# A change to a kernel

A Trainium2 kernel in Tile for eight cores. Each change is traced through the code before it is run; then its result is given, and at the end why.

## The inputs

From the reference program:

~~~python
kernel_name = 'mk_xattn_ffn_d1_seqx_r4_3b9cda'
~~~

The reference program's inputs, by name, type and shape, before any split over the cores:

~~~text
x: bfloat16 [8, 256, 512]
ctx_2048: bfloat16 [8, 256, 512]
mask_Bx1x2048_fk1: bfloat16 [8, 1, 512]
L0_xattn_Wq: bfloat16 [256, 256]
L0_xattn_bq: bfloat16 [256]
L0_xattn_Wk: bfloat16 [256, 256]
L0_xattn_bk: bfloat16 [256]
L0_xattn_Wv: bfloat16 [256, 256]
L0_xattn_bv: bfloat16 [256]
L0_ffn_router_w: bfloat16 [8, 512]
L0_ffn_shared_gate: bfloat16 [352, 512]
L0_ffn_shared_up: bfloat16 [352, 512]
L0_ffn_shared_down: bfloat16 [512, 352]
L0_ffn_w_gate: bfloat16 [8, 352, 512]
L0_ffn_w_up: bfloat16 [8, 352, 512]
L0_ffn_w_down: bfloat16 [8, 512, 352]
~~~

## The kernel

This version passes the check below.

~~~python
from contextlib import ExitStack
import concourse.bass as bass
import concourse.tile as tile
from concourse import mybir
from concourse.kernels.custom_comms.operand import get_peer_info
from concourse.libnrt import PhysicalAddress
from concourse.replica_groups import logical_to_physical_core_id
AF = mybir.ActivationFunctionType
ALU = mybir.AluOpType
F32 = mybir.dt.float32
BF = mybir.dt.bfloat16
ENG = mybir.EngineType
P = 128
C = 256
T = 512
H = 16
D = 16
E = 8
I = 352
CH = (0, 128, 224)
KC = (P, 96, P)
CAP = 64
def input_shard_spec():
    ax = ("core_a", "core_b", "hbm")
    return {
        "x": (ax, None, None),
        "ctx_2048": (ax, None, None),
        "mask_Bx1x2048_fk1": (ax, None, None),
    }
def kernel(tc, ins, outs):
    nc = tc.nc
    x = ins["x"][0]
    ctx = ins["ctx_2048"][0]
    mask = ins["mask_Bx1x2048_fk1"][0]
    out = outs[0]
    with ExitStack() as st:
        cst = st.enter_context(tc.sbuf_pool(name="cst", bufs=1))
        wp = st.enter_context(tc.sbuf_pool(name="wp", bufs=1))
        act = st.enter_context(tc.sbuf_pool(name="act", bufs=1))
        wk = st.enter_context(tc.sbuf_pool(name="wk", bufs=2))
        pw = st.enter_context(tc.sbuf_pool(name="pw", bufs=3))
        ps_s = st.enter_context(tc.psum_pool(name="ps_s", bufs=5))
        ps_o = st.enter_context(tc.psum_pool(name="ps_o", bufs=1))
        ps_m = st.enter_context(tc.psum_pool(name="ps_m", bufs=2))
        x_sb = act.tile([P, 2, T], BF, name="x_sb")
        c_sb = act.tile([P, 2, T], BF, name="c_sb")
        rows = cst.tile([1, 3 * C + T], BF, name="rows")
        par = cst.tile([1, 2, P], BF, name="par")
        colf = cst.tile([P, 10], F32, name="colf")
        bqp = cst.tile([P, 1], F32, name="bqp")
        okt = cst.tile([P, 86], F32, name="okt")
        okm = cst.tile([P, 1], BF, name="okm")
        bad = cst.tile([1, 1], mybir.dt.int32, name="bad")
        ones = cst.tile([P, P], BF, name="ones")
        rw_sb = cst.tile([E, T], BF, name="rw_sb")
        mhalf = cst.tile([P, 2], F32, name="mhalf")
        wT = {n: wp.tile([P, 2, C], BF, name="wT" + n) for n in "kqv"}
        qp = act.tile([P, 4, T], BF, name="qp")
        kp = act.tile([P, 2, T], BF, name="kp")
        va = act.tile([P, 4, H, 32], BF, name="va")
        qin = act.tile([P, 2, T], BF, name="qin")
        xin = act.tile([P, 4, 2, P], BF, name="xin")
        rw9 = cst.tile([P, 4, 9], BF, name="rw9")
        nsrw = cst.tile([P, E], F32, name="nsrw")
        warm = cst.tile([P, T], BF, name="warm")
        bvr = rows[:, 2 * C:3 * C]
        mrow = rows[:, 3 * C:3 * C + T]
        mTf = colf[:, 4:8]
        on2 = act.tile([P, 2, 4, 2, P], BF, name="on2")
        res = act.tile([P, 2, T], F32, name="res")
        osb = act.tile([P, 2, T], BF, name="osb")
        every = [act.tile([P, 7, T // n], BF, name=f"every{i}") for i, n in enumerate((1, 2, 2))]
        wg = [wp.tile([P, 4, 2 * I], BF, name=f"wg{p}") for p in range(4)] + [wp.tile([P, 4, I], BF, name="wg4")]
        wu = [wp.tile([P, 4, 2 * I], BF, name=f"wu{p}") for p in range(4)] + [wp.tile([P, 4, I], BF, name="wu4")]
        wd = [wp.tile([P, 3, 2 * T], BF, name=f"wd{p}") for p in range(4)] + [wp.tile([P, 3, T], BF, name="wd4")]
        def load_w(p):
            if p == 4:
                sg, su, sd = ins["L0_ffn_shared_gate"], ins["L0_ffn_shared_up"], ins["L0_ffn_shared_down"]
            else:
                sg, su = (ins[n][2 * p:2 * p + 2].rearrange("e i h -> (e i) h") for n in ("L0_ffn_w_gate", "L0_ffn_w_up"))
                sd = ins["L0_ffn_w_down"][2 * p:2 * p + 2].rearrange("e h i -> (e h) i")
            nc.sync.dma_start_transpose(out=wg[p][:], in_=sg[:, :])
            nc.sync.dma_start_transpose(out=wu[p][:], in_=su[:, :])
            nc.sync.dma_start_transpose(out=wd[p][:, 0:2, :], in_=sd[:, 0:256])
            nc.sync.dma_start_transpose(out=wd[p][:, 2:3, :], in_=sd[:, 224:352])
        st.enter_context(tc.manual_schedule(engines={ENG.PE, ENG.Pool, ENG.SP, ENG.DVE, ENG.Activation}))
        nc.sync.dma_start(out=x_sb[:], in_=x.rearrange("(k p) t -> p k t", p=P))
        nc.scalar.dma_start(out=c_sb[:], in_=ctx.rearrange("(k p) t -> p k t", p=P))
        for n in "kqv":
            nc.sync.dma_start_transpose(out=wT[n][:], in_=ins["L0_xattn_W" + n][:, :])
        nc.scalar.dma_start(out=rw_sb[:], in_=ins["L0_ffn_router_w"][:, :])
        for p in (4, 0, 1, 2, 3):
            load_w(p)
        ident = cst.tile([P, P], BF, name="ident")
        triu = cst.tile([P, P], BF, name="triu")
        iot = cst.tile([P, E, CAP], BF, name="iot")
        nc.vector.memset(warm[:], 0.0)
        nc.vector.memset(ones[:], 1.0)
        nc.vector.memset(mhalf[:], -0.5)
        nc.vector.memset(rw9[:, :, 8:9], 1.0 / T)
        nc.vector.memset(par[:], 0.0)
        nc.vector.memset(okt[:], 1.0)
        nc.vector.memset(va[:], 0.0)
        for q in range(2):
            nc.vector.memset(par[:, q, :].rearrange("p (j q d) -> p j q d", q=2, d=D)[:, :, q, :], 1.0)
        nc.gpsimd.dma_start(out=rows[:, 0:C], in_=ins["L0_xattn_bk"].rearrange("(o c) -> o c", o=1))
        nc.gpsimd.dma_start(out=rows[:, C:2 * C], in_=ins["L0_xattn_bq"].rearrange("(o c) -> o c", o=1))
        nc.gpsimd.dma_start(out=mrow, in_=mask[:, :])
        nc.gpsimd.dma_start(out=bvr, in_=ins["L0_xattn_bv"].rearrange("(o c) -> o c", o=1))
        nc.gpsimd.memset(ident[:], 1.0)
        nc.gpsimd.affine_select(out=ident[:], in_=ident[:], pattern=[[-1, P]], base=0,
                                channel_multiplier=1, compare_op=ALU.is_equal, fill=0.0)
        s6 = wk.tile([P, 2, 6], F32, name="s6a")
        mva = wk.tile([P, 2, 2], F32, name="mva")
        rsa = wk.tile([P, 2], F32, name="rsa")
        for k in range(2):
            nc.vector.bn_stats(out=s6[:, k, :], in_=x_sb[:, k, :])
        for k in range(2):
            nc.vector.bn_aggr(out=mva[:, k, :], in_=s6[:, k, :])
        nc.vector.tensor_scalar(out=rsa[:].unsqueeze(2), in0=mva[:, :, 1:2], scalar1=1e-5, scalar2=None, op0=ALU.add)
        nc.gpsimd.tensor_tensor(out=rsa[:], in0=rsa[:], in1=mhalf[:], op=ALU.pow)
        nc.gpsimd.memset(triu[:], 1.0)
        nc.gpsimd.affine_select(out=triu[:], in_=triu[:], pattern=[[1, P]], base=0,
                                channel_multiplier=-1, compare_op=ALU.is_ge, fill=0.0)
        nc.gpsimd.iota(iot[:], pattern=[[0, E], [1, CAP]], base=1, channel_multiplier=0,
                       allow_small_or_imprecise_dtypes=True)
        for ev in every:
            nc.gpsimd.memset(ev[:], 0.0)
        PRO, ATT, TAIL = range(3)
        phase = [PRO, 0]
        def mt(shape, dt):
            phase[1] += 1
            if phase[0] == ATT or phase[0] == TAIL and phase[1] % 7 >= 5:
                return ps_m.tile(shape, dt, name="m")
            return ps_s.tile(shape, dt, name="s")
        def evac(dst, src, n):
            if phase[0] == TAIL and n % 2 == 0:
                nc.scalar.copy(out=dst, in_=src)
            else:
                nc.vector.tensor_copy(dst, src)
        def dummy(n, w=T):
            pt = mt([P, T], F32)
            for _ in range(n):
                nc.tensor.matmul(pt[:, 0:w], lhsT=warm[:, 0:P], rhs=warm[:, 0:w], start=True, stop=True)
        def cols():
            pt = mt([P, T], F32)
            srcs = [rows[:, n * P:(n + 1) * P] for n in range(4)] + [mrow[:, n * P:(n + 1) * P] for n in range(4)] + [par[:, q, :] for q in range(2)]
            for n, r in enumerate(srcs):
                nc.tensor.matmul(pt[:, n:n + 1], lhsT=r, rhs=ones[0:1, 0:1], start=True, stop=True)
            nc.vector.tensor_copy(colf[:], pt[:, 0:10])
            nc.vector.tensor_tensor(out=bqp[:], in0=colf[:, 2:3], in1=colf[:, 8:9], op=ALU.mult)
            nc.vector.tensor_tensor(out=okt[:, 80:84], in0=mTf, in1=mTf, op=ALU.mult)
            nc.vector.tensor_tensor(out=okt[:, 80:84], in0=okt[:, 80:84], in1=mTf, op=ALU.is_equal)
        def xtrans():
            pt = mt([P, 4, 2, P], BF)
            for m in range(2):
                for t4 in range(4):
                    nc.tensor.transpose(pt[:, t4, m, :], x_sb[:, m, t4 * P:(t4 + 1) * P], ident[:])
            nc.scalar.copy(out=xin[:], in_=pt[:])
        def proj(n, src, f):
            pt = mt([P, T], F32)
            for k in range(2):
                nc.tensor.matmul(pt[:], lhsT=wT[n][:, k, f * P:(f + 1) * P], rhs=src[:, k, :], start=(k == 0), stop=(k == 1))
            return pt
        def projk(f):
            pt = proj("k", c_sb, f)
            nc.vector.tensor_scalar(out=kp[:, f, :], in0=pt[:], scalar1=colf[:, f:f + 1], scalar2=None, op0=ALU.add)
        def projq(f):
            pt = proj("q", qin, f)
            for q in range(2):
                if f == 0 and q == 0:
                    nc.scalar.activation(out=qp[:, 0, :], in_=pt[:], func=AF.Identity, scale=colf[:, 8:9], bias=bqp[:])
                else:
                    nc.vector.tensor_scalar(out=qp[:, 2 * f + q, :], in0=pt[:], scalar1=colf[:, 2 + f:3 + f],
                                            scalar2=colf[:, 8 + q:9 + q], op0=ALU.add, op1=ALU.mult)
        def vproj(sc):
            pt = mt([P, T], F32)
            for k in range(2):
                nc.tensor.matmul(pt[:, 0:C], lhsT=c_sb[:, k, sc * P:(sc + 1) * P], rhs=wT["v"][:, k, :],
                                 start=(k == 0), stop=False)
            nc.tensor.matmul(pt[:, 0:C], lhsT=ones[0:1, :], rhs=bvr, start=False, stop=True)
            nc.vector.tensor_scalar(out=va[:, sc, :, 0:16], in0=pt[:, 0:C].rearrange("p (h d) -> p h d", d=D),
                                    scalar1=mTf[:, sc:sc + 1], scalar2=None, op0=ALU.mult)
            nc.vector.tensor_copy(va[:, sc, :, 16:17], mTf[:, sc:sc + 1].unsqueeze(2).to_broadcast([P, H, 1]))
        def rwprep():
            rps = mt([P, 4, E], BF)
            for k in range(4):
                nc.tensor.transpose(rps[:, k, :], rw_sb[:, k * P:(k + 1) * P], ident[0:E, 0:E])
            nc.vector.tensor_copy(rw9[:, :, 0:E], rps[:])
        def rwsum():
            pt = mt([P, T], F32)
            for k in range(4):
                nc.tensor.matmul(pt[:, 0:E], lhsT=ones[:], rhs=rw9[:, k, 0:E], start=(k == 0), stop=(k == 3))
            nc.vector.tensor_scalar(out=nsrw[:], in0=pt[:, 0:E], scalar1=-1.0, scalar2=None, op0=ALU.mult)
        pes, ots = {}, {}
        ahead = []
        def busy(n):
            if not ahead:
                ahead.append(ps_s.tile([P, T], F32, name="s"))
            for _ in range(n):
                nc.tensor.matmul(ahead[0][:], lhsT=warm[:, 0:P], rhs=warm[:], start=True, stop=True)
        def scores(i):
            g, sc = divmod(i, 4)
            pe = pes[i] = pw.tile([P, 4, T], BF, name="pe")
            for j in range(4):
                sps = ahead.pop() if ahead else ps_s.tile([P, T], F32, name="s")
                nc.tensor.matmul(sps[:], lhsT=kp[32 * j:32 * j + 32, g // 2, sc * P:(sc + 1) * P],
                                 rhs=qp[32 * j:32 * j + 32, g, :], start=True, stop=True)
                nc.scalar.activation(out=pe[:, j, :], in_=sps[:], func=AF.Exp, scale=0.25)
        def av(i):
            g, sc = divmod(i, 4)
            f, q = divmod(g, 2)
            if sc == 0:
                ots[g] = ps_o.tile([P, 4, 4, 32], F32, name="o")
            ot, pe = ots[g], pes.pop(i)
            for j in range(4):
                for t4 in range(4):
                    nc.tensor.matmul(ot[:, t4, j, :], lhsT=pe[:, j, t4 * P:(t4 + 1) * P], rhs=va[:, sc, 8 * f + 2 * j + q, :],
                                     start=(sc == 0 and j == 0 and t4 == 0), stop=(sc == 3 and j == 3 and t4 == 3),
                                     skip_group_check=True)
            if sc == 3:
                rc = wk.tile([P, 4, 4, 1], F32, name="rc")
                of = wk.tile([P, 4, 4, D], F32, name="of")
                ok4 = okt[:, 16 * g:16 * g + 16].rearrange("p (k j o) -> p k j o", k=4, j=4)
                nc.vector.reciprocal(rc[:], ot[:, :, :, 16:17])
                nc.vector.tensor_tensor(out=rc[:], in0=rc[:], in1=mTf.unsqueeze(2).unsqueeze(3).to_broadcast([P, 4, 4, 1]), op=ALU.mult)
                nc.vector.tensor_tensor(out=of[:], in0=ot[:, :, :, 0:16], in1=rc[:].to_broadcast([P, 4, 4, D]), op=ALU.mult)
                nc.vector.tensor_scalar(out=ok4, in0=ot[:, :, :, 16:17], scalar1=1e-15, scalar2=None, op0=ALU.is_gt)
                nc.vector.scalar_tensor_tensor(out=ok4, in0=ot[:, :, :, 16:17], scalar=1e20, in1=ok4, op0=ALU.is_lt, op1=ALU.mult)
                hi, lo = (on2[:, n, :, f, :].rearrange("p k (j q d) -> p k j q d", q=2, d=D)[:, :, :, q, :] for n in range(2))
                nc.vector.tensor_copy(hi, of[:])
                nc.vector.tensor_tensor(out=lo, in0=of[:], in1=hi, op=ALU.subtract)
        def ffn_tile(m):
            lgs = wk.tile([P, 9], F32, name="lgs")
            lgm = wk.tile([P, E], F32, name="lgm")
            mx = wk.tile([P, 8], F32, name="mx")
            nm = wk.tile([P, 1], F32, name="nm")
            msk = wk.tile([P, E], BF, name="msk")
            pr = wk.tile([P, E], F32, name="pr")
            sm = wk.tile([P, 1], F32, name="sm")
            cbh = wk.tile([P, E], BF, name="cbh")
            posm = wk.tile([P, E], BF, name="posm")
            s6 = wk.tile([P, 6], F32, name="s6")
            mv = wk.tile([P, 2], F32, name="mv")
            rs = wk.tile([P, 1], F32, name="rs")
            rs1 = wk.tile([P, 1], F32, name="rs1")
            nmr = wk.tile([P, 1], F32, name="nmr")
            xb = wk.tile([P, T], BF, name="xb")
            xT = wk.tile([P, 4, P], BF, name="xT")
            oh = wk.tile([P, E, CAP], BF, name="oh")
            ohc = wk.tile([P, E, CAP], BF, name="ohc")
            ohT = wk.tile([P, 4, P], BF, name="ohT")
            xg = wk.tile([P, 4, E * CAP], BF, name="xg")
            ths = wk.tile([P, 3, P], F32, name="ths")
            hs = wk.tile([P, 3, P], BF, name="hs")
            ysb = wk.tile([P, 4, T], BF, name="ysb")
            st8 = {}
            def A():
                xa = st8["xa"] = mt([P, T], F32)
                lg = mt([P, T], F32)
                nc.tensor.matmul(xa[:], lhsT=ident[:], rhs=x_sb[:, m, :], start=True, stop=False, skip_group_check=True)
                for n in range(2):
                    for t4 in range(4):
                        nc.tensor.matmul(xa[:, t4 * P:(t4 + 1) * P], lhsT=on2[:, n, t4, m, :], rhs=ident[:], start=False,
                                         stop=(n == 1), skip_group_check=True)
                for n in range(3):
                    for t4 in range(4):
                        lhsT = xin[:, t4, m, :] if n == 0 else on2[:, n - 1, t4, m, :]
                        nc.tensor.matmul(lg[:, 0:9], lhsT=lhsT, rhs=rw9[:, t4, :], start=(n == 0 and t4 == 0), stop=(n == 2 and t4 == 3))
                nc.vector.bn_stats(out=s6[:], in_=xa[:])
                nc.vector.tensor_copy(lgs[:], lg[:, 0:9])
                nc.vector.bn_aggr(out=mv[:], in_=s6[:])
                nc.vector.scalar_tensor_tensor(out=lgm[:], in0=nsrw[:], scalar=lgs[:, 8:9], in1=lgs[:, 0:E], op0=ALU.mult, op1=ALU.add)
                nc.vector.tensor_scalar(out=rs[:], in0=mv[:, 1:2], scalar1=1e-5, scalar2=None, op0=ALU.add)
                nc.gpsimd.tensor_tensor(out=rs[:], in0=rs[:], in1=mhalf[:, 0:1], op=ALU.pow)
                nc.vector.max(out=mx[:], in_=lgm[:])
                nc.vector.tensor_scalar(out=msk[:], in0=lgm[:], scalar1=mx[:, 1:2], scalar2=None, op0=ALU.is_ge)
            def B():
                xa = st8["xa"]
                pp = mt([P, T], F32)
                nc.tensor.matmul(pp[:, 0:E], lhsT=triu[:], rhs=msk[:], start=True, stop=True)
                nc.vector.tensor_tensor(out=posm[:], in0=pp[:, 0:E], in1=msk[:], op=ALU.mult)
                nc.vector.tensor_tensor(out=oh[:], in0=iot[:], in1=posm[:].unsqueeze(2).to_broadcast([P, E, CAP]), op=ALU.is_equal)
                nc.vector.tensor_scalar(out=xb[:], in0=xa[:], scalar1=mv[:, 0:1], scalar2=rs[:], op0=ALU.subtract, op1=ALU.mult)
                nc.vector.tensor_scalar(out=rs1[:], in0=rs[:], scalar1=1.0, scalar2=None, op0=ALU.add)
                nc.vector.scalar_tensor_tensor(out=nmr[:], in0=mv[:, 0:1], scalar=-1.0, in1=rs[:], op0=ALU.mult, op1=ALU.mult)
                nc.vector.scalar_tensor_tensor(out=nm[:], in0=mx[:, 0:1], scalar=-1.0, in1=rs[:], op0=ALU.mult, op1=ALU.mult)
                if m:
                    nc.scalar.activation(out=res[:, m, :], in_=xa[:], func=AF.Identity, scale=rs1[:], bias=nmr[:])
                else:
                    nc.vector.tensor_scalar(out=res[:, m, :], in0=xa[:], scalar1=rs1[:], scalar2=nmr[:], op0=ALU.mult, op1=ALU.add)
            def C():
                xtp = mt([P, 4, P], BF)
                for t4 in range(4):
                    nc.tensor.transpose(xtp[:, t4, :], xb[:, t4 * P:(t4 + 1) * P], ident[:])
                evac(xT[:], xtp[:], 0)
            def G(n):
                for k in (2 * n, 2 * n + 1):
                    gx = mt([P, T], F32)
                    nc.tensor.matmul(gx[:], lhsT=xb[:, k * P:(k + 1) * P], rhs=oh[:].rearrange("p e c -> p (e c)"), start=True, stop=True)
                    evac(xg[:, k, :], gx[:], k + 1)
            def W():
                nc.vector.tensor_scalar(out=okt[:, 64 + 8 * m:72 + 8 * m], in0=posm[:], scalar1=float(CAP), scalar2=None, op0=ALU.is_le)
                nc.vector.reduce_sum(out=okt[:, 84 + m:85 + m], in_=msk[:], axis=mybir.AxisListType.X)
                nc.vector.tensor_scalar(out=okt[:, 84 + m:85 + m], in0=okt[:, 84 + m:85 + m], scalar1=2.0, scalar2=None, op0=ALU.is_equal)
                nc.scalar.activation(out=pr[:], in_=lgm[:], func=AF.Exp, bias=nm[:], scale=rs[:], accum_out=sm[:])
                nc.vector.reciprocal(sm[:], sm[:])
                nc.vector.scalar_tensor_tensor(out=cbh[:], in0=pr[:], scalar=sm[:], in1=msk[:], op0=ALU.mult, op1=ALU.mult)
                nc.vector.tensor_tensor(out=ohc[:], in0=oh[:], in1=cbh[:].unsqueeze(2).to_broadcast([P, E, CAP]), op=ALU.mult)
            def shared(w):
                dst = mt([P, 3, P], F32)
                for j in range(3):
                    for k in range(4):
                        nc.tensor.matmul(dst[:, j, :], lhsT=w[:, k, CH[j]:CH[j] + P], rhs=xT[:, k, :], start=(k == 0), stop=(k == 3))
                return dst
            def S1():
                gs = shared(wg[4])
                nc.scalar.activation(out=ths[:], in_=gs[:], func=AF.Tanh, scale=0.5)
            def S2():
                us = shared(wu[4])
                nc.vector.scalar_tensor_tensor(out=hs[:], in0=ths[:], scalar=1.0, in1=us[:], op0=ALU.add, op1=ALU.mult)
            def ex(e):
                p, h = divmod(e, 2)
                if h == 0:
                    st8[p] = wk.tile([P, 2, 3, CAP], BF, name="he")
                gu = mt([P, 2, 3, CAP], F32)
                for w_i, w in enumerate((wg[p], wu[p])):
                    for j in range(3):
                        for k in range(4):
                            nc.tensor.matmul(gu[:, w_i, j, :], lhsT=w[:, k, h * I + CH[j]:h * I + CH[j] + P],
                                             rhs=xg[:, k, e * CAP:(e + 1) * CAP], start=(k == 0), stop=(k == 3))
                th = wk.tile([P, 3, CAP], F32, name="th")
                nc.scalar.activation(out=th[:], in_=gu[:, 0], func=AF.Tanh, scale=0.5)
                nc.vector.scalar_tensor_tensor(out=st8[p][:, h], in0=th[:], scalar=1.0, in1=gu[:, 1], op0=ALU.add, op1=ALU.mult)
            def O():
                otp = mt([P, 4, P], BF)
                for p4 in range(4):
                    nc.tensor.transpose(otp[:, p4, :], ohc[:, 2 * p4:2 * p4 + 2, :].rearrange("p e c -> p (e c)"), ident[:])
                nc.vector.tensor_copy(ohT[:], otp[:])
            def dn(p):
                yp = mt([P, T], F32)
                for j in range(3):
                    for h in range(2):
                        nc.tensor.matmul(yp[h * 64:h * 64 + 64, :], lhsT=st8[p][0:KC[j], h, j, :],
                                         rhs=wd[p][0:KC[j], j, h * T:(h + 1) * T], start=(j == 0), stop=(j == 2))
                evac(ysb[:, p, :], yp[:], p + 1)
            def Z(c, n):
                acc = mt([P, T // n], F32)
                sl = slice(c * T // n, (c + 1) * T // n)
                for p in (0, 1, 2, 4, 3):
                    if p < 4:
                        nc.tensor.matmul(acc[:], lhsT=ohT[:, p, :], rhs=ysb[:, p, sl], start=(p == 0), stop=(p == 3))
                        continue
                    for j in range(3):
                        nc.tensor.matmul(acc[:], lhsT=hs[0:KC[j], j, :], rhs=wd[4][0:KC[j], j, sl], start=False, stop=False)
                nc.vector.scalar_tensor_tensor(out=osb[:, m, sl], in0=acc[:], scalar=0.5, in1=res[:, m, sl], op0=ALU.mult, op1=ALU.add)
            def general():
                A()
                B()
                C()
                S1()
                S2()
                rank = wk.tile([P, E], F32, name="rank")
                cmp = wk.tile([P, E], F32, name="cmp")
                yac = wk.tile([P, T], F32, name="yac")
                nc.vector.memset(rank[:], 0.0)
                for e in range(E):
                    nc.vector.tensor_scalar(out=cmp[:], in0=lgm[:], scalar1=lgm[:, e:e + 1], scalar2=None, op0=ALU.is_lt)
                    nc.vector.tensor_tensor(out=rank[:], in0=rank[:], in1=cmp[:], op=ALU.add)
                    if e < E - 1:
                        nc.vector.tensor_scalar(out=cmp[:, e + 1:E], in0=lgm[:, e + 1:E], scalar1=lgm[:, e:e + 1], scalar2=None, op0=ALU.is_equal)
                        nc.vector.tensor_tensor(out=rank[:, e + 1:E], in0=rank[:, e + 1:E], in1=cmp[:, e + 1:E], op=ALU.add)
                nc.vector.tensor_scalar(out=msk[:], in0=rank[:], scalar1=1.5, scalar2=None, op0=ALU.is_lt)
                nc.scalar.activation(out=pr[:], in_=lgm[:], func=AF.Exp, bias=nm[:], scale=rs[:], accum_out=sm[:])
                nc.vector.reciprocal(sm[:], sm[:])
                nc.vector.scalar_tensor_tensor(out=cbh[:], in0=pr[:], scalar=sm[:], in1=msk[:], op0=ALU.mult, op1=ALU.mult)
                nc.vector.tensor_copy(cmp[:], cbh[:])
                for e in range(E):
                    p, h = divmod(e, 2)
                    gd = mt([P, 3, P], F32)
                    ud = mt([P, 3, P], F32)
                    for dst, w in ((gd, wg[p]), (ud, wu[p])):
                        for j in range(3):
                            for k in range(4):
                                nc.tensor.matmul(dst[:, j, :], lhsT=w[:, k, h * I + CH[j]:h * I + CH[j] + P], rhs=xT[:, k, :],
                                                 start=(k == 0), stop=(k == 3))
                    td = wk.tile([P, 3, P], F32, name="td")
                    hd = wk.tile([P, 3, P], BF, name="hd")
                    nc.scalar.activation(out=td[:], in_=gd[:], func=AF.Tanh, scale=0.5)
                    nc.vector.scalar_tensor_tensor(out=hd[:], in0=td[:], scalar=1.0, in1=ud[:], op0=ALU.add, op1=ALU.mult)
                    yd = mt([P, T], F32)
                    for j in range(3):
                        nc.tensor.matmul(yd[:], lhsT=hd[0:KC[j], j, :], rhs=wd[p][0:KC[j], j, h * T:(h + 1) * T], start=(j == 0), stop=(j == 2))
                    if e:
                        nc.vector.scalar_tensor_tensor(out=yac[:], in0=yd[:], scalar=cmp[:, e:e + 1], in1=yac[:], op0=ALU.mult, op1=ALU.add)
                    else:
                        nc.vector.tensor_scalar(out=yac[:], in0=yd[:], scalar1=cmp[:, e:e + 1], scalar2=None, op0=ALU.mult)
                ysh = mt([P, T], F32)
                for j in range(3):
                    nc.tensor.matmul(ysh[:], lhsT=hs[0:KC[j], j, :], rhs=wd[4][0:KC[j], j, :], start=(j == 0), stop=(j == 2))
                nc.vector.tensor_tensor(out=yac[:], in0=yac[:], in1=ysh[:], op=ALU.add)
                nc.vector.scalar_tensor_tensor(out=res[:, m, :], in0=yac[:], scalar=0.5, in1=res[:, m, :], op0=ALU.mult, op1=ALU.add)
            def cancel():
                for t in (xT, xg, ths, hs, ysb, ohT):
                    nc.vector.memset(t[:], 0.0)
                for p in range(4):
                    if p in st8:
                        nc.vector.memset(st8[p][:], 0.0)
            table = dict(general=general, cancel=cancel, A=A, B=B, C=C, G0=lambda: G(0), G1=lambda: G(1), W=W, S1=S1, S2=S2, O=O, Z=lambda: Z(0, 1), Za=lambda: Z(0, 2), Zb=lambda: Z(1, 2))
            for e in range(E):
                table[f"e{e}"] = lambda e=e: ex(e)
            for p in range(4):
                table[f"d{p}"] = lambda p=p: dn(p)
            return table
        def send(cc, n, m, sl):
            for arm in tc.SwitchCoreId([ENG.Pool], n=128):
                rank = arm.logical % 8
                chip = [PhysicalAddress.from_phys(logical_to_physical_core_id(arm.logical - rank + r)) for r in range(8)]
                if rank:
                    to = get_peer_info(arm.pa, chip[0])
                    cc.remote_dma(every[n][:, rank - 1, :], osb[:, m, sl], remote_sem=cc.sems[n], pid=chip[0].pnc,
                                  routing_id=chip[0].rid, dma_engine_mask=to.peer_dma_mask)
                else:
                    cc.wait_entry_barrier(synchronizes=[])
                    masks = [get_peer_info(c, arm.pa).peer_dma_mask for c in chip[1:]]
                    cc.wait_inc(cc.sems[n], sum(k.bit_count() for k in masks), acquire=[every[n][:]])
            nc.scalar.dma_start(out=out[0, m * P:(m + 1) * P, sl], in_=osb[:, m, sl])
            nc.sync.dma_start(out=out[1:8, m * P:(m + 1) * P, sl].rearrange("r p f -> p r f"), in_=every[n][:])
        tiles = ffn_tile(0), ffn_tile(1)
        def safe():
            nc.vector.tensor_reduce(out=okm[:], in_=okt[:], op=ALU.min, axis=mybir.AxisListType.X)
            pt = mt([P, T], F32)
            nc.tensor.matmul(pt[0:1, 0:1], lhsT=okm[:], rhs=ones[:, 0:1], start=True, stop=True)
            nc.vector.tensor_scalar(out=bad[:], in0=pt[0:1, 0:1], scalar1=-1.0, scalar2=float(P), op0=ALU.mult, op1=ALU.add)
        def attention_general():
            vs = pw.tile([P, 4, T], BF, name="pe")
            for sc in range(4):
                pt = mt([P, T], F32)
                for k in range(2):
                    nc.tensor.matmul(pt[:, 0:C], lhsT=c_sb[:, k, sc * P:(sc + 1) * P], rhs=wT["v"][:, k, :], start=(k == 0), stop=False)
                nc.tensor.matmul(pt[:, 0:C], lhsT=ones[0:1, :], rhs=bvr, start=False, stop=True)
                nc.vector.tensor_copy(vs[:, sc, 0:C], pt[:, 0:C])
            big = pw.tile([P, 4, T], BF, name="pe")
            smb, mk, nb = (t[:] for t in (wk.tile([P, T], F32, name=f"gm{n}") for n in range(3)))
            pt = mt([P, T], F32)
            nc.tensor.matmul(pt[:], lhsT=ones[0:1, :], rhs=mrow, start=True, stop=True)
            nc.vector.tensor_copy(smb, pt[:])
            for t4 in range(4):
                nc.vector.tensor_scalar(out=mk, in0=smb, scalar1=mTf[:, t4:t4 + 1], scalar2=None, op0=ALU.mult)
                nc.vector.tensor_scalar(out=nb, in0=mk, scalar1=1.0, scalar2=1e6, op0=ALU.subtract, op1=ALU.mult)
                for h in range(H):
                    f, j, q = h // 8, h % 8 // 2, h % 2
                    dot = wk.tile([P, T], F32, name="dot")
                    gmx = wk.tile([P, 1], F32, name="gmx")
                    gsm = wk.tile([P, 1], F32, name="gsm")
                    gof = wk.tile([P, D], F32, name="gof")
                    pt = mt([P, T], F32)
                    nc.tensor.matmul(pt[:], lhsT=qp[32 * j:32 * j + 32, 2 * f + q, t4 * P:(t4 + 1) * P], rhs=kp[32 * j:32 * j + 32, f, :],
                                     start=True, stop=True)
                    nc.vector.scalar_tensor_tensor(out=dot[:], in0=pt[:], scalar=0.25, in1=mk, op0=ALU.mult, op1=ALU.mult)
                    nc.vector.tensor_tensor(out=dot[:], in0=dot[:], in1=nb, op=ALU.add)
                    nc.vector.reduce_max(out=gmx[:], in_=dot[:], axis=mybir.AxisListType.X)
                    nc.vector.tensor_scalar(out=gmx[:], in0=gmx[:], scalar1=-1.0, scalar2=None, op0=ALU.mult)
                    nc.scalar.activation(out=dot[:], in_=dot[:], func=AF.Exp, bias=gmx[:], accum_out=gsm[:])
                    nc.vector.tensor_tensor(out=big[:, 0, :], in0=dot[:], in1=mk, op=ALU.mult)
                    pT = mt([P, 4, P], BF)
                    for sc in range(4):
                        nc.tensor.transpose(pT[:, sc, :], big[:, 0, sc * P:(sc + 1) * P], ident[:])
                    nc.vector.tensor_copy(big[:, 1, :], pT[:].rearrange("p k t -> p (k t)"))
                    po = mt([P, T], F32)
                    for sc in range(4):
                        nc.tensor.matmul(po[:, 0:D], lhsT=big[:, 1, sc * P:(sc + 1) * P], rhs=vs[:, sc, D * h:D * h + D],
                                         start=(sc == 0), stop=(sc == 3))
                    nc.vector.reciprocal(gsm[:], gsm[:])
                    nc.vector.tensor_scalar(out=gof[:], in0=po[:, 0:D], scalar1=gsm[:], scalar2=None, op0=ALU.mult)
                    hi, lo = (on2[:, n, t4, f, 32 * j + 16 * q:32 * j + 16 * q + D] for n in range(2))
                    nc.vector.tensor_copy(hi, gof[:])
                    nc.vector.tensor_tensor(out=lo, in0=gof[:], in1=hi, op=ALU.subtract)
        def fallback():
            n_bad = nc.values_load(bad[0:1, 0:1], engines=(ENG.PE, ENG.Activation, ENG.DVE, ENG.Pool), min_val=0, max_val=P)
            with tc.If(n_bad > 0, preferred_fallthrough_block=True, label="slow"):
                attention_general()
                run("general.0")
                nc.vector.tensor_copy(osb[:, 0, :], res[:, 0, :])
                run("general.1 cancel.1")
        def hint():
            tc.mark_branch_hint_location("slow", hint="LikelyTaken", engines=(ENG.PE, ENG.Activation, ENG.DVE, ENG.Pool))
        def run(names):
            for name in names.split():
                {"safe": safe, "fallback": fallback, "hint": hint}.get(name, lambda: tiles[int(name[-1])][name[:-2]]())()
        dummy(8)
        cols()
        xtrans()
        for k in range(2):
            nc.vector.tensor_scalar(out=qin[:, k, :], in0=x_sb[:, k, :], scalar1=mva[:, k, 0:1], scalar2=rsa[:, k:k + 1],
                                    op0=ALU.subtract, op1=ALU.mult)
        projk(0)
        projq(0)
        scores(0)
        phase[0] = ATT
        vproj(0)
        def w(n):
            return lambda: busy(n)
        def fns(*names):
            return [lambda n=n: run(n) for n in names]
        pre = {0: [lambda: vproj(1)], 1: [lambda: vproj(2)], 2: [lambda: vproj(3)], 3: [w(1), rwsum], 4: [lambda: projk(1)],
               5: [lambda: projq(1)], 6: [w(1)], 7: [w(2)], 9: fns("B.0"), 10: [w(1)], 11: fns("G1.0"), 12: [w(1)],
               13: fns("O.0"), 14: fns("e2.0"), 15: fns("d0.0", "e3.0")}
        post = {0: [w(1)], 1: [w(1)], 2: [rwprep, w(1)], 3: [w(1)], 4: [w(1)], 5: [w(1)], 6: [w(1)], 8: fns("A.0"), 9: [w(2)],
                10: fns("G0.0"), 11: fns("C.0", "W.0"), 12: fns("e0.0"), 13: fns("e1.0")}
        for i in range(16):
            if i < 15:
                scores(i + 1)
            for fn in pre.get(i, ()):
                fn()
            av(i)
            for fn in post.get(i, ()):
                fn()
        phase[0] = TAIL
        run("S1.0 d1.0 A.1 S2.0 e4.0 e5.0 e6.0 B.1 d2.0 e7.0 G0.1 G1.1 C.1 d3.0 W.1 S1.1 e0.1 hint e1.1 Z.0 safe O.1 e2.1 d0.1 e3.1 fallback e4.1 d1.1 e5.1 e6.1 d2.1 e7.1 S2.1 d3.1 Za.1 Zb.1")
        with tc.collective(replica_groups=[list(range(8))], shared_outs=[e[:] for e in every], sems=3) as cc:
            send(cc, 0, 0, slice(0, T))
            send(cc, 1, 1, slice(0, T // 2))
            send(cc, 2, 1, slice(T // 2, T))
~~~

## The check

Each version is built for the chip and then run in the instruction-level simulator with its race detector on. The run must end, and the outputs must be finite and agree with the reference within bounds. A version can fail by a data race, a semaphore race, a deadlock, NaN or inf, wrong values, a read of memory that it has not written, or a refusal by the build. The simulator fills memory that was never written with NaN and refuses most reads of bytes that still belong to an earlier tile. Tile gives a tile its slot at its first write; tiles of one tag take their slots in the order in which the code first writes them, while other ready work may be reordered; a deadlock over slots is found when the kernel is built. The race detector takes semaphore waits and drains, with what follows from them, as order. Queue order serves between TensorE's matmuls and transposes, except in the row-tile case below; on another engine it does not order a compute instruction's write after an earlier compute instruction's read, whatever the distance. It also counts as data races, when nothing orders them, two engines on one PSUM bank and 32-partition quadrant, reads included; two matmuls from different row tiles of one tiling mode into one bank and quadrant; and two Pool instructions in which different Q7 cores both read or both write the same 16 partitions, the cores being counted from each operand's start partition. A wait on an engine's compute instruction covers its earlier compute instructions. Most reads of SBUF or PSUM bytes last written under another tensor's name are refused, padding included.

## Change 1, to the kernel above

~~~diff
--- before.py
+++ after.py
@@ -10,6 +10,7 @@
 F32 = mybir.dt.float32
 BF = mybir.dt.bfloat16
 ENG = mybir.EngineType
+IF_ENG = (ENG.PE, ENG.Activation, ENG.DVE, ENG.Pool)
 P = 128
 C = 256
 T = 512
@@ -476,15 +477,16 @@
                     hi, lo = (on2[:, n, t4, f, 32 * j + 16 * q:32 * j + 16 * q + D] for n in range(2))
                     nc.vector.tensor_copy(hi, gof[:])
                     nc.vector.tensor_tensor(out=lo, in0=gof[:], in1=hi, op=ALU.subtract)
+        def hint():
+            n_bad.append(nc.values_load(bad[0:1, 0:1], engines=IF_ENG, min_val=0, max_val=P))
+            tc.mark_branch_hint_location("slow", hint=n_bad[0], engines=IF_ENG)
+        n_bad = []
         def fallback():
-            n_bad = nc.values_load(bad[0:1, 0:1], engines=(ENG.PE, ENG.Activation, ENG.DVE, ENG.Pool), min_val=0, max_val=P)
-            with tc.If(n_bad > 0, preferred_fallthrough_block=True, label="slow"):
+            with tc.If(n_bad[0] > 0, preferred_fallthrough_block=True, label="slow"):
                 attention_general()
                 run("general.0")
                 nc.vector.tensor_copy(osb[:, 0, :], res[:, 0, :])
                 run("general.1 cancel.1")
-        def hint():
-            tc.mark_branch_hint_location("slow", hint="LikelyTaken", engines=(ENG.PE, ENG.Activation, ENG.DVE, ENG.Pool))
         def run(names):
             for name in names.split():
                 {"safe": safe, "fallback": fallback, "hint": hint}.get(name, lambda: tiles[int(name[-1])][name[:-2]]())()
@@ -517,7 +519,7 @@
             for fn in post.get(i, ()):
                 fn()
         phase[0] = TAIL
-        run("S1.0 d1.0 A.1 S2.0 e4.0 e5.0 e6.0 B.1 d2.0 e7.0 G0.1 G1.1 C.1 d3.0 W.1 S1.1 e0.1 hint e1.1 Z.0 safe O.1 e2.1 d0.1 e3.1 fallback e4.1 d1.1 e5.1 e6.1 d2.1 e7.1 S2.1 d3.1 Za.1 Zb.1")
+        run("S1.0 d1.0 A.1 S2.0 e4.0 e5.0 e6.0 B.1 d2.0 e7.0 G0.1 G1.1 C.1 d3.0 W.1 S1.1 e0.1 e1.1 Z.0 safe O.1 hint e2.1 d0.1 e3.1 e4.1 fallback d1.1 e5.1 e6.1 d2.1 e7.1 S2.1 d3.1 Za.1 Zb.1")
         with tc.collective(replica_groups=[list(range(8))], shared_outs=[e[:] for e in every], sems=3) as cc:
             send(cc, 0, 0, slice(0, T))
             send(cc, 1, 1, slice(0, T // 2))
~~~

### Trace

1. The diff, hunk by hunk.
 - Hunk 1 adds the constant `IF_ENG`, the same four engines that were listed inline before.
 - Hunk 2 moves `values_load(bad...)` out of `fallback` into `hint`, stores it in the list `n_bad`, and passes the value as `hint=n_bad[0]` in place of `"LikelyTaken"`. `fallback` tests `n_bad[0] > 0`.
 - Hunk 3 changes the tail order. `hint` moves from before `e1.1` to after `O.1`, and `fallback` moves from after `e3.1` to after `e4.1`. Touched by the second move: tile 1's expert tiles, tag `he` in pool `wk` (`bufs=2`), tag `th`, and the `mt` PSUM rotation.

2. Python names. Does `hint` see `n_bad` before it is bound? `n_bad = []` runs while the kernel body is traced, and `run("... hint ...")` comes much later. The string calls `hint` once, then `fallback`, so `n_bad[0]` exists and holds one value. That closes on the call order.

3. Who writes `bad` before the load? `safe` writes it: `nc.vector.tensor_scalar(out=bad[:], in0=pt[0:1, 0:1], ...)`. The new order is `safe O.1 hint`, so the write precedes the load in code. Tile derives the read-after-write wait on the four loading engines. The int32 [1,1] operand is the same as before. The register now lives across `e2.1 d0.1 e3.1 e4.1`, none of which loads another register. No stale value appears.

4. Do the `okt` inputs of `safe` still precede it? `W.0` and `W.1` run earlier and `safe` has not moved relative to them. Unchanged.

5. Now `e4.1` ahead of `fallback`. `ex(4)` gives p=2, h=0, so it runs `st8[p] = wk.tile([P, 2, 3, CAP], BF, name="he")`, and its first write is the DVE instruction `out=st8[p][:, h]`. The sequence of `he` tiles, with two slots:
 - Tile 0: p0 slot 0, p1 slot 1, p2 slot 0, p3 slot 1. Their last readers are `d0.0` to `d3.0`, and `d3.0` precedes `e0.1`. `cancel.0` is never called (`run("general.0")`, then `general.1 cancel.1`).
 - Tile 1: `e0.1` puts p0 in slot 0 and `e2.1` puts p1 in slot 1. `e4.1` needs a slot for p2, which must be p0's slot.

6. When is tile 1's p0 released? `d0.1` reads it, before `e4.1`. Is that its last access? `cancel` contains `for p in range(4): if p in st8: nc.vector.memset(st8[p][:], 0.0)`. `st8` is a dictionary from which nothing is popped, so key 0 is still there at `fallback`. At that moment the keys are "xa", 0, 1 and 2. Hence `cancel.1` accesses p0, p1 and p2, and p0's last accessor is the memset inside the `If`.

7. Same count for the earlier order. There `fallback` followed `e3.1`, so the keys were 0 and 1: two live `he` tiles in two slots, and `e4.1` took p0's slot after the memset. Moving `e4.1` ahead makes three tiles live over two slots.

8. Could reordering rescue it, by issuing the `If` before the p2 write? The block also memsets `st8[2]`, the very tile that `e4.1` first writes, so that memset must follow `e4.1`'s write. DVE is also listed in `manual_schedule`, and both instructions are on DVE. The p2 write needs p0's release; the release needs the `If`'s memset of p0; the `If` is one unit and follows the p2 write. That is a cycle on every schedule, independent of whether the branch would be taken at run time.

9. Remaining places. Tag `th`: each tile is written by ACT and read by the DVE instruction in the same `ex`; `cancel` does not name it, so two slots suffice. `gu` is consumed inside the same `ex`, so the changed place in the `mt` rotation leaves no PSUM tile open across the block. Values, had it been built: after a taken branch `xg` and `st8[2]` are zero, so `e5.1` would write (tanh 0 + 1)·0 = 0 and p2's contribution would vanish as intended. `hint` with a register value has no deciding line here; the Trainium skill does not say.

10. Ranking. The register-valued hint is an uncertain refusal at most. The `he` cycle is certain from the printed lines: three tiles kept alive by `cancel.1` over `bufs=2`. The forecast is a slot deadlock on the p2 tile of `e4.1`, found at build.

Verdict before the run: it deadlocks (chance of passing: 4 in 100).

### Result

The version deadlocked.

~~~text
concourse.bass_interp.DeadlockException: Deadlock detected!
Tile he_1474 (needed by I-1502, InstTensorScalarPtr from kernel.py::335) is waiting for a slot of tag 'he' (without tag= or offset=, a tile's tag is its name) of pool 'wk' (bufs=2); all of that tag's slots are held by he_1316, he_1409.
If the tiles on a line above must be live at the same time, raise bufs= for their tag or give some of them another tag.
Core 0, ins I-1503, BassTileConditionalBlock from kernel.py::485 deadlocked waiting for instruction I-1502, InstTensorScalarPtr from kernel.py::335 to complete in instruction I-1503
Core 0, ins I-4077, InstMatmult from kernel.py::345 deadlocked waiting for instruction I-4074, InstMemset from kernel.py::409 to complete in instruction I-4077
Core 0, ins I-4077, InstMatmult from kernel.py::345 deadlocked waiting for instruction I-4062, InstMatmult from kernel.py::401 to start in instruction I-4077
Core 0, ins I-4077, InstMatmult from kernel.py::345 deadlocked waiting for instruction I-1503, BassTileConditionalBlock from kernel.py::485 to start in instruction I-4077
Core 0, ins I-4078, InstMatmult from kernel.py::345 deadlocked waiting for instruction I-4074, InstMemset from kernel.py::409 to complete in instruction I-4078
Core 0, ins I-4078, InstMatmult from kernel.py::345 deadlocked waiting for instruction I-4062, InstMatmult from kernel.py::401 to start in instruction I-4078
Core 0, ins I-4078, InstMatmult from kernel.py::345 deadlocked waiting for instruction I-4077, InstMatmult from kernel.py::345 to start in instruction I-4078
Core 0, ins I-4079, InstMatmult from kernel.py::345 deadlocked waiting for instruction I-4078, InstMatmult from kernel.py::345 to start in instruction I-4079
Core 0, ins I-4079, InstMatmult from kernel.py::345 deadlocked waiting for instructio
~~~

## Why change 1 failed

Another version passed the same check. Against the failing version:

~~~diff
--- before.py
+++ after.py
@@ -345,6 +345,7 @@
                         nc.tensor.matmul(yp[h * 64:h * 64 + 64, :], lhsT=st8[p][0:KC[j], h, j, :],
                                          rhs=wd[p][0:KC[j], j, h * T:(h + 1) * T], start=(j == 0), stop=(j == 2))
                 evac(ysb[:, p, :], yp[:], p + 1)
+                del st8[p]
             def Z(c, n):
                 acc = mt([P, T // n], F32)
                 sl = slice(c * T // n, (c + 1) * T // n)
~~~

Moving `fallback` behind `e4.1` makes three `he` tiles live at once on tag `he` of pool `wk`, `bufs=2`. `e0.1`, `e2.1` and `e4.1` each create one with `st8[p] = wk.tile([P, 2, 3, CAP], BF, name="he")`. `cancel.1`, inside the `If`, runs `if p in st8: nc.vector.memset(st8[p][:], 0.0)`, and nothing drops a key, so it touches p0, p1 and p2.

The first write of p2's tile (I-1502, waiting as he_1474) needs p0's slot. That slot is freed only after p0's last access, a memset in the conditional block. The block, I-1503, must follow I-1502, because it also memsets p2's tile. The message names this pair and shows both slots held by he_1316 and he_1409, likely p0 and p1. The deciding rule, that a slot is freed after the tile's last accessor, comes from Tile's release rule; the message shows the resulting cycle.

The repair's `del st8[p]` at the end of `dn` removes key 0 in `d0.1`, so `cancel.1` clears only p1 and p2, and p0's last reader is `d0.1`. This is a cure: p0's product is already in `ysb`, which `cancel` zeroes.

In the kernel before the change the same memset stood, protected by `fallback` coming before `e4.1`, with keys 0 and 1 only.

On a chip. The build stops while the instructions are being ordered, so no program exists and nothing reaches a chip.

The trace in hindsight. The forecast was right. Steps 5 to 8 decided it: three tiles over two slots, with the conditional block both after p2's write and before p0's release. The message confirms that cycle between I-1502 and I-1503. Step 9 left the register-valued `hint=n_bad[0]` open; the passing version keeps it, so the check accepts it. Its remark that zeroed `xg` and `st8[2]` remove p2's contribution also holds for the passing version, where key 2 remains at `fallback`, because `d2.1` follows it. Whether the slow branch gives right values is not run in the failing version.

To carry over. When a conditional block is moved past code that creates tiles, list every tile that the block still names, cleanup loops over a dictionary included, and count them against `bufs` of their tag at the new place.
